# A change to a kernel

A Trainium2 kernel in raw Bass. Each change is traced through the code before it is run; then its result is given, and at the end why.

## The inputs

From the reference program:

~~~python
kernel_name = 'mk_prb_d1_jaxref_r8_8d8976'
~~~

The reference program's inputs, by name, type and shape:

~~~text
L0_attn_x: float32 [16, 256, 128]
L0_attn_Wq: float32 [1024, 128]
L0_attn_Wk: float32 [1024, 128]
L0_attn_Wv: float32 [1024, 128]
L0_attn_Wa: float32 [1024, 128]
L0_attn_ba: float32 [1024]
L0_attn_Wb: float32 [16, 128]
L0_attn_bb: float32 [16]
L0_attn_Wg: float32 [16, 128]
L0_attn_bg: float32 [16]
L0_attn_WaR: float32 [1024, 128]
L0_attn_baR: float32 [1024]
L0_attn_Wo: float32 [128, 1024]
L0_attn_ln_w: float32 [128]
L0_attn_ln_b: float32 [128]
L0_ffn_w1_w: float32 [512, 128]
L0_ffn_w1_s: float32 [512]
L0_ffn_w2_w: float32 [512, 128]
L0_ffn_w2_s: float32 [512]
L0_ffn_h1_w: float32 [512, 512]
L0_ffn_h1_s: float32 [512]
L0_ffn_h2_w: float32 [512, 512]
L0_ffn_h2_s: float32 [512]
L0_ffn_w3_w: float32 [128, 512]
L0_ffn_w3_s: float32 [128]
~~~

## The kernel

This version passes the check below. Parts that the changes do not touch are left out, as marked.

~~~python
import math
from contextlib import ExitStack
import numpy as np
import concourse.bass as bass
from concourse import mybir
F32 = mybir.dt.float32
I32 = mybir.dt.int32
ALU = mybir.AluOpType
ACT = mybir.ActivationFunctionType
AX = mybir.AxisListType
P = 128
B, T, DM = 16, 256, 128
H, DH = 16, 64
DI = H * DH
HID = 512
# ... lines 16 to 32 left out
FFN_TOK = 512
GROUPS = B * T // FFN_TOK
LANE_STEPS = 2 * (BASE - 1) + 1
OPS = 6
# ... lines 37 to 43 left out
SEMAPHORES = {
    "ld_const": "constants loaded", "ld_x0": "x of the first group loaded", "ld_x": "x of the other groups loaded",
    "ld_up": "weights and scales of FFN's first layer loaded", "ld_h1": "those of the second", "ld_h2": "those of the third", "ld_w3": "those of the last",
# ... lines 47 to 51 left out
    "up_ps": "up and gate products of 128 hidden units", "silu_sb": "silu of the gate", "h1_sb": "hidden layer 1",
    "g1_ps": "products of layer 2", "g1_sb": "their gelu", "g2_ps": "products of layer 3", "g2_sb": "their gelu",
    "down_ps": "down products", "down_used": "they are scaled", "ffn_added": "acc holds them",
# ... lines 55 to 84 left out
    out[:, M_ID:M_ID + P] = r == c
    out[:, M_BD:M_BD + P] = (r // DH) == (c // DH)
    s, t = r % C, np.arange(C)[None, :]
    for kind, strict in enumerate((1, 0, 1)):
        out[:, M_TRI + kind * C:M_TRI + (kind + 1) * C] = s + strict <= t
    for i in range(2):
        out[:, M_Z0 + i * BASE:M_Z0 + (i + 1) * BASE] = (r // SUB % 2 == i) & (r % SUB < BASE)
    out[:, M_Z1:M_Z1 + SUB] = r % C < SUB
    return out
def delta_rule_layer(nc, x, win, woT, wbg_in, bbg_in, nb_in, lnw, lnb,
                     w1T, w2T, h1T, h2T, w3T, s1, s2, sh1, sh2, s3, consts, out):
    ctx = ExitStack()
    with ctx:
        def sb(name, cols, dt=F32, rows=P):
            return ctx.enter_context(nc.sbuf_tensor(name, [rows, cols], dt))
        bank = [ctx.enter_context(nc.psum_tensor(f"bank{i}", [P, 512], F32)) for i in range(8)]
        s = {name: ctx.enter_context(nc.semaphore(name)) for name in SEMAPHORES}
        cst = sb("cst", NCONST)
        small = sb("small", 4)
        xhT = sb("xhT", B * T)
        nba = sb("nba", 4 * QD)
        lnp = sb("lnp", 2)
        bbg = sb("bbg", 4 * QD)
        acc = sb("acc", B * T)
        betas = sb("betas", NM * NQ)
        wbg = sb("wbg", 2 * H)
        ident = cst[:, M_ID:M_ID + P]
        def v3(ap, a):
            return ap.rearrange("p (a c) -> p a c", a=a)
        def v4(ap, a, b):
            return ap.rearrange("p (a b c) -> p a b c", a=a, b=b)
        block = ctx.enter_context(nc.Block())
        with ExitStack() as px:
            def sx(name, cols):
                return px.enter_context(nc.sbuf_tensor(name, [P, cols], F32))
            xa = sx("xa", B * T)
            xc = sx("xc", B * T)
            sq = sx("sq", B * T)
        def ring(name, n, cols):
            return [sb(f"{name}{i}", cols) for i in range(n)]
        AS = ring("AS", 3, NCH * 2 * 3 * C)
        AR = ring("AR", 3, NCH * 2 * 2 * C)
        rst = sb("rst", 2 * T)
        XF = sb("XF", NM * C)
        lane_x = sb("lane_x", LANE_W)
# ... lines 130 to 135 stand in the diff
                return pa.enter_context(nc.sbuf_tensor(name, [P, cols], F32))
            hw1 = sa("hw1", 4 * HID)
            hw2 = sa("hw2", 4 * HID)
            w3 = sa("w3", 4 * DM)
            hA = sa("hA", 4 * FFN_TOK)
            hB = sa("hB", 4 * FFN_TOK)
            dn = sa("dn", FFN_TOK)
            s3b = sa("s3b", DM)
            sc = sa("sc", 16)
            w1 = sa("w1", HID)
            w2 = sa("w2", HID)
            st = sa("st", 4 * NBLK)
            behind = sa("behind", LATE_COLS - (8 * HID + 4 * DM + 9 * FFN_TOK + DM + 16 + 2 * HID + 4 * NBLK))
            bsum = sa("bsum", 16 * NQ)
            xnT = sa("xnT", B * T)
            silu = sa("silu", 4 * FFN_TOK)
        with ExitStack() as pb:
            def sbb(name, cols, rows=P):
                return pb.enter_context(nc.sbuf_tensor(name, [rows, cols], F32))
            def ringb(name, n, cols):
                return [sbb(f"{name}{i}", cols) for i in range(n)]
            KQF_late = [sbb(f"KQF{i}", 10 * (T - C)) for i in (2, 3)]
            vt_late = [sbb("vt3", 2 * T)]
            kendT = ringb("kendT", 2, 4 * (T - C))
            Zf = ringb("Zf", 2, NM * C)
            Xc = sbb("Xc", NM * SUB)
            P1 = Xc
            Sst = ringb("Sst", 2, P)
            Rst = ringb("Rst", 2, P)
            wS = ringb("wS", 2, P)
            yS = ringb("yS", 2, P)
            wR = ringb("wR", 2, P)
            yR = ringb("yR", 2, P)
            rS = ringb("rS", 2, P)
            oS = sbb("oS", 2 * T)
            KQF = ringb("KQF", 2, 10 * (T - C)) + KQF_late
            vt = ringb("vt", 3, 2 * T) + vt_late
            q = sbb("q", 2 * T)
            n2 = sbb("n2", 2 * T)
            kn = sbb("kn", 2 * T)
            ksq = kn
            ea1 = sbb("ea1", 2 * (T - C))
            dk = sbb("dk", 4 * T + 2 * T + NM)
            cum = sbb("cum", 4 * T)
            erel = sbb("erel", 4 * T)
# ... lines 181 to 193 left out
        PA0, PA1, PR0, PR1, IV, SB, RB, OB = bank
# ... lines 195 to 212 left out
        def _(sp):
            def tiles(t, lo, hi):
                return t[:, lo * DM:hi * DM].rearrange("p (n m) -> p n m", n=hi - lo), x[lo * P:hi * P, :].rearrange("(n p) m -> p n m", p=P)
            sp.dma_start(*tiles(xa, 0, 4)).then_inc(s["ld_x0"], 16)
            sp.dma_start(w1[:, :], w1T).then_inc(s["ld_up"], 16)
            sp.dma_start(sc[:, 0:4], s1).then_inc(s["ld_up"], 16)
            sp.dma_start(sc[:, 4:8], s2).then_inc(s["ld_up"], 16)
            sp.dma_start(v3(hw1[:, :], 4), h1T.rearrange("(k p) n -> p k n", p=P)).then_inc(s["ld_h1"], 16)
            sp.dma_start(sc[:, 8:12], sh1).then_inc(s["ld_h1"], 16)
            sp.dma_start(v3(hw2[:, :], 4), h2T.rearrange("(k p) n -> p k n", p=P)).then_inc(s["ld_h2"], 16)
            sp.dma_start(sc[:, 12:16], sh2).then_inc(s["ld_h2"], 16)
            sp.dma_start(v3(w3[:, :], 4), w3T.rearrange("(k p) n -> p k n", p=P)).then_inc(s["ld_w3"], 16)
# ... lines 225 to 310 left out
        def _(pe):
            def turn(i, src, gr):
# ... lines 313 to 316 left out
                for j in range(4):
                    n = 4 * gr + j
                    ins = pe.transpose(bank[7][:, j * P:(j + 1) * P], src[:, n * P:(n + 1) * P], ident)
# ... lines 320 to 326 left out
            def beta_gamma(half):
# ... lines 328 to 331 left out
                for n in range(half * 32, half * 32 + 32):
                    for h in range(2):
                        ins = pe.matmul(bank[7][hd[h], (n % 32) * 16:(n % 32 + 1) * 16], xhT[:, n * C:(n + 1) * C], wbg[:, h * H:(h + 1) * H], start=True, stop=True)
                ins.then_inc(s["bg_ps"], 1)
            def first_layer(g):
# ... lines 337 to 339 left out
                for o in range(4):
# ... lines 341 to 343 left out
                    tok = xnT[:, g * FFN_TOK:(g + 1) * FFN_TOK]
                    pe.matmul(bank[2 * (o % 2)][:, :], w1[:, o * P:(o + 1) * P], tok, start=True, stop=True)
                    pe.matmul(bank[2 * (o % 2) + 1][:, :], w2[:, o * P:(o + 1) * P], tok, start=True, stop=True).then_inc(s["up_ps"], 1)
            def second_layer(g):
                if g == 0:
                    pe.wait_ge(s["ld_h1"], 16 * 2)
                for o in range(4):
                    if o < 2 and g:
                        pe.wait_ge(s["g2_sb"], 4 * g - 2 + o + 1)
                    if o >= 2:
                        pe.wait_ge(s["g1_sb"], 4 * g + o - 1)
                    for k in range(4):
                        if o == 0:
                            pe.wait_ge(s["h1_sb"], 4 * g + k + 1)
                        ins = pe.matmul(bank[4 + o % 2][:, :], hw1[:, k * HID + o * P:k * HID + (o + 1) * P], hA[:, k * FFN_TOK:(k + 1) * FFN_TOK], start=(k == 0), stop=(k == 3))
                    ins.then_inc(s["g1_ps"], 1)
            def third_layer(g):
                if g == 0:
                    pe.wait_ge(s["ld_h2"], 16 * 2)
                for o in range(4):
                    pe.wait_ge(s["g1_sb"], 4 * g + 3 + (o > 0))
                    if o >= 2:
                        pe.wait_ge(s["g2_sb"], 4 * g + o - 1)
                    for k in range(4):
                        if o == 0 and k == 3:
                            pe.wait_ge(s["g1_sb"], 4 * g + 4)
                        ins = pe.matmul(bank[4 + o % 2][:, :], hw2[:, k * HID + o * P:k * HID + (o + 1) * P], hB[:, k * FFN_TOK:(k + 1) * FFN_TOK], start=(k == 0), stop=(k == 3))
                    ins.then_inc(s["g2_ps"], 1)
            def last_layer(g):
                if g == 0:
                    pe.wait_ge(s["ld_w3"], 16 * 2)
                else:
                    pe.wait_ge(s["down_used"], g)
                for tb in range(4):
                    for k in range(4):
                        if tb == 0:
                            pe.wait_ge(s["g2_sb"], 4 * g + k + 1)
                        ins = pe.matmul(bank[6][:, tb * P:(tb + 1) * P], hA[:, k * FFN_TOK + tb * P:k * FFN_TOK + (tb + 1) * P], w3[:, k * DM:(k + 1) * DM], start=(k == 0), stop=(k == 3))
                ins.then_inc(s["down_ps"], 1)
            turn_xn(0)
            for g in range(GROUPS):
                first_layer(g)
                if g == GROUPS - 1:
                    break
                if 1 <= g <= 2:
                    turn_xn(3 * g - 1)
                elif 3 <= g <= 5:
                    turn_xh(3 * g - 9)
                elif g == 6:
                    beta_gamma(1)
                second_layer(g)
                if 1 <= g <= 2:
# ... lines 396 to 401 stand in the diff
                elif 3 <= g <= 4:
                    turn_xh(3 * g - 7)
                elif g == 5:
                    beta_gamma(0)
# ... lines 406 to 427 stand in the diff
                return wts[n // B % 2][:, kind * 256 + p * P:kind * 256 + (p + 1) * P]
            def project_kq(n):
                need(pe, "w_loaded", (n // B + 1) * 16)
                need(pe, "kn", n)
                need(pe, "vt_sb", n)
                for p in range(2):
                    ins = pe.matmul(PA0[:, p * T:(p + 1) * T], wcol(n, 1, p), xh(n), start=True, stop=True)
                ins.then_inc(s["k_ps"], 1)
# ... lines 436 to 471 stand in the diff
                    for h in range(2):
# ... lines 473 to 481 stand in the diff
                dst = (PR0, PR1)[g % 2]
                need(pe, "kp", n + 1)
                need(pe, "qq", n + 1)
                need(pe, "kdiag", n + 1)
                need(pe, "kfar", n + 1)
                need(pe, "pr_sb", OPS * n + g - 1)
                for ci, c in enumerate(chunks):
                    for p in range(2):
                        m = (y * 2 + p) * NCH + c
                        o = (ci * 2 + p) * kinds * C
                        for i in range(2):
                            for h in range(2):
                                rhs = v3(kq[hd[h], :], 5)[:, kq_first:kq_first + kinds, p * T + c * C + i * SUB:p * T + c * C + (i + 1) * SUB]
                                ins = pe.matmul(v3(dst[hd[h], o:o + kinds * C], kinds)[:, :, i * SUB:(i + 1) * SUB],
                                                Kt[hd[h], m * 96 + i * SUB:m * 96 + i * SUB + C], rhs, start=True, stop=True)
                ins.then_inc(s["pr_ps"], 1)
            def level0_nx(n):
                need(pe, "x_in", (n + 1) * 4 * 16)
                need(pe, "n_sb", 2 * n + 2)
                need(pe, "z1", n)
                need(pe, "acc_add", n - 1)
                if n == 0:
                    pe.wait_ge(s["ffn_added"], GROUPS)
                for y in range(2):
                    for c in range(NCH):
                        for p in range(2):
                            m = y * 2 * NCH + c * 2 + p
                            for h in range(2):
                                ins = pe.matmul(IV[hd[h], m * SUB:(m + 1) * SUB], prod(n, y, c, p, 0)[hd[h], :],
                                                v4(XF[hd[h], :], NM, 2)[:, m, :, 0:BASE], start=True, stop=True)
                ins.then_inc(s["nx0"], 1)
            def level0_zd(n):
                need(pe, "p0_sb", n + 1)
                need(pe, "zt", n + 1)
                for m in range(NM):
                    for h in range(2):
                        ins = pe.matmul(IV[hd[h], m * SUB:(m + 1) * SUB], P0[hd[h], m * C:(m + 1) * C],
                                        v4(Zf[n % 2][hd[h], :], NM, 2)[:, m, :, BASE:], start=True, stop=True)
                ins.then_inc(s["zd0"], 1)
            def level1_nx(n):
                need(pe, "xc", n + 1)
                for y in range(2):
                    for c in range(NCH):
                        for p in range(2):
# ... lines 526 to 634 left out
            def project_out(n):
# ... lines 636 to 639 left out
                for b in range(2):
                    for p in range(2):
                        ins = pe.matmul(IV[:, b * DM:(b + 1) * DM], oS[:, p * T + b * P:p * T + (b + 1) * P], wo[:, p * DM:(p + 1) * DM],
# ... lines 643 to 710 left out
                    s_p(k - 1, 2)
                if d:
                    level0_nx(k)
                if e:
                    r_w(k - 1, 2)
                if a:
                    project_a(k + 3)
                if e:
                    s_w(k - 1, 3)
                if d:
                    level0_zd(k)
                if e:
                    r_y(k - 1, 2)
                    s_y(k - 1, 3)
                    r_o(k - 1, 1)
                if a:
                    project_r(k + 3)
                if d:
                    level1_nx(k)
            for k in range(-3, LAST + 3):
                body(k)
        @block.vector
        def _(dve):
            chain = [0]
            def link(ins):
                chain[0] += 1
                ins.then_inc(s["dve_link"], 1)
                dve.wait_ge(s["dve_link"], chain[0])
            def norm(i, src, cen, tmp, dst, lo, hi):
                def n3(t):
                    return t[:, lo * DM:hi * DM].rearrange("p (n m) -> p n m", n=hi - lo)
                def bc(col):
                    return col.unsqueeze(2).to_broadcast([P, hi - lo, DM])
                mean, var, std, rstd = (st[:, k * NBLK + lo:k * NBLK + hi] for k in range(4))
                link(dve.tensor_reduce(mean, n3(src), axis=AX.X, op=ALU.add))
                link(dve.tensor_scalar(mean, mean, 1.0 / DM, None, ALU.mult))
                link(dve.tensor_tensor(n3(cen), n3(src), bc(mean), ALU.subtract))
                link(dve.tensor_tensor(n3(tmp), n3(cen), n3(cen), ALU.mult))
                link(dve.tensor_reduce(var, n3(tmp), axis=AX.X, op=ALU.add))
                dve.tensor_scalar(var, var, 1.0 / DM, None, ALU.mult).then_inc(s["stat_ready"], 1)
                dve.wait_ge(s["rstd_sq"], i + 1)
                link(dve.reciprocal(rstd, std))
                dve.tensor_tensor(n3(dst), n3(cen), bc(rstd), ALU.mult).then_inc(s["xn_ready"], 1)
            def hidden(g):
# ... lines 755 to 763 stand in the diff
                dve.wait_ge(s["bg_ps"], half + 1)
                dve.tensor_tensor(v3(bsum[:, half * 512:(half + 1) * 512], 32), v3(bank[7][:, :], 32),
                                  bbg[:, :].unsqueeze(1).to_broadcast([P, 32, 4 * QD]), ALU.add).then_inc(s["bg_add"], 1)
            def add_ffn(g):
                dve.wait_ge(s["ld_w3"], 16 * 2)
                dve.wait_ge(s["down_ps"], g + 1)
                dve.tensor_tensor(v3(dn[:, :], 4), v3(bank[6][:, :], 4), s3b[:, :].unsqueeze(1).to_broadcast([P, 4, DM]), ALU.mult).then_inc(s["down_used"], 1)
                dve.wait_ge(s["down_used"], g + 1)
                dve.wait_ge(s["acc_init"], 1)
                av = acc[:, g * FFN_TOK:(g + 1) * FFN_TOK]
                dve.tensor_tensor(av, av, dn[:, :], ALU.add).then_inc(s["ffn_added"], 1)
            dve.memset(small[:, 0:1], 1.0)
            dve.memset(small[:, 1:2], 0.5 * NORM_SHIFT * math.log(2.0))
            dve.memset(small[:, 2:3], EPS).then_inc(s["consts_set"], 1)
            dve.wait_ge(s["ld_x0"], 16)
            norm(0, xa, xc, sq, xc, 0, 4)
            dve.wait_ge(s["ld_up"], 16 * 4)
            for g in range(GROUPS):
                hidden(g)
                if g == 0:
                    dve.wait_ge(s["ld_x"], 16)
                    norm(1, xa, xc, sq, xc, 4, NBLK)
                    dve.wait_ge(s["xn_ready"], 2)
                    dve.tensor_tensor(acc[:, :], xa[:, :], xc[:, :], ALU.add).then_inc(s["acc_init"], 1)
                elif g == 1:
                    dve.wait_ge(s["acc_init"], 1)
                    norm(2, xc, sq, xa, sq, 0, NBLK)
                    dve.wait_ge(s["ld_small"], 16 * 6)
                    dve.wait_ge(s["root_set"], 1)
                    dve.memset(small[:, 3:4], LN_FLOOR)
                    dve.tensor_scalar(nba[:, :], nba[:, :], -1.0, None, ALU.mult).then_inc(s["nba"], 1)
# ... lines 795 to 801 stand in the diff
            dve.wait_ge(s["ready"], 1)
            cum_m = cum[:, :].rearrange("p (m i t) -> p m i t", m=NM, i=2)
            def clamp_s(n):
                need(dve, "ea_sb", n + 1)
                dve.tensor_scalar(ea[:, 0:2 * T], ea[:, 0:2 * T], EXP_MAX, None, ALU.min).then_inc(s["cl_s"], 1)
            def clamp_r(n):
                need(dve, "er_sb", n + 1)
                dve.tensor_scalar(ea[:, 2 * T:], ea[:, 2 * T:], EXP_MAX, None, ALU.min).then_inc(s["cl_r"], 1)
            def norm_k(n):
                need(dve, "rn_sb", n + 1)
                need(dve, "kfull", n)
                need(dve, "kfar", n)
                dve.scalar_tensor_tensor(out=kn[:, :], in0=n2[:, :], scalar=RN_MAX, in1=PA0[:, :], op0=ALU.min, op1=ALU.mult).then_inc(s["kn"], 1)
            def running_sums(n, y):
                need(dve, ("ls_sb", "lr_sb")[y], n + 1)
                if y == 0:
                    need(dve, "e_full", n)
# ... lines 819 to 824 stand in the diff
                dve.tensor_tensor(dk[:, 0:4 * T].rearrange("p (g t) -> p g t", t=SUB), cv,
                                  cv[:, :, MID:MID + 1].to_broadcast([P, 2 * NM, SUB]), ALU.subtract).then_inc(s["dm"], 1)
            def both(t):
                return t[:, :].unsqueeze(1).to_broadcast([P, 2, 2 * T])
            def scale_blocks(n, y):
                need(dve, "pr_sb", OPS * n + (NCH, OPS)[y])
                nv = (AS, AR)[y][n % 3][:, :].rearrange("p (c r k t) -> p c r k t", c=NCH, r=2, t=C)[:, :, :, 0, :]
                bv = betas[:, n * NM + y * 8:n * NM + y * 8 + 8].rearrange("p (r c) -> p c r", r=2).unsqueeze(3).to_broadcast([P, NCH, 2, C])
                dve.tensor_tensor(nv, nv, bv, ALU.mult).then_inc(s["n_sb"], 1)
            def own_half(n):
                need(dve, "e_k", n + 1)
                need(dve, "kn", n + 1)
                need(dve, "pr_ps", OPS * n)
                need(dve, "kend", n)
                for y in range(2):
                    ins = dve.tensor_tensor(v4(Kt[:, y * 8 * 96:(y + 1) * 8 * 96], 8, 3)[:, :, 0:3:2, :], v4(ek[:, y * 2 * T:(y + 1) * 2 * T], 8, 2), v4(kn[:, :], 8, 2), ALU.mult)
                ins.then_inc(s["kdiag"], 1)
            def operands_k(n):
                need(dve, "e_rel", n + 1)
                need(dve, "kn", n + 1)
                need(dve, "pr_ps", OPS * n)
                dve.tensor_tensor(v3(kq[:, :], 5)[:, 0:4:3, :], v3(erel[:, :], 2), both(kn), ALU.mult).then_inc(s["kk"], 1)
            def operands_q(n):
                need(dve, "e_rel", n + 1)
                need(dve, "q_sb", n + 1)
                need(dve, "pr_ps", OPS * n)
                dve.tensor_tensor(v3(kq[:, :], 5)[:, 1:5:3, :], v3(erel[:, :], 2), both(q), ALU.mult).then_inc(s["qq"], 1)
            def operands_prev(n):
                need(dve, "kk", n + 1)
                kv = v3(kq[:, :], 5)
                dve.scalar_tensor_tensor(out=kv[:, 2], in0=ea[:, 0:2 * T], scalar=1.0, in1=kv[:, 0], op0=ALU.add, op1=ALU.mult).then_inc(s["kp"], 1)
            def mask_products(n, g):
                need(dve, "pr_ps", OPS * n + g + 1)
                src = (PR0, PR1)[g % 2]
                if g < NCH:
                    dst, kinds, reps = AS[n % 3][:, g * 6 * C:(g + 1) * 6 * C], 3, 2
                else:
# ... lines 862 to 872 stand in the diff
                need(dve, "zt", n + 1)
                mask = v3(cst[:, M_Z0:M_Z0 + SUB].bitcast(I32), 2).unsqueeze(1).to_broadcast([P, NM, 2, BASE])
                src = v4(IV[:, :], NM, 2)
                zv = Zf[n % 2][:, :].rearrange("p (m i e t) -> p m i e t", m=NM, i=2, e=2)[:, :, :, 1, :]
                dve.copy_predicated(zv, mask, src).then_inc(s["z0"], 1)
            def turn_level0(n):
                need(dve, "z0", n + 1)
                need(dve, "nx1", n)
                dve.transpose(v3(Xc[:, :], NM), v3(Zf[n % 2][:, :], NM)[:, :, 0:SUB]).then_inc(s["xc"], 1)
            def level1(n):
                need(dve, "zd1", n + 1)
                mask = cst[:, M_Z1:M_Z1 + SUB].bitcast(I32).unsqueeze(1).to_broadcast([P, NM, SUB])
                dve.copy_predicated(v3(Zf[n % 2][:, :], NM)[:, :, SUB:], mask, v3(IV[:, :], NM)).then_inc(s["z1"], 1)
            def turn_keys(n):
                need(dve, "k_in", (n + 1) * 4 * 16)
                need(dve, "rs_ps", 3 * (n - 1))
                dve.transpose(v4(kendT[n % 2][:, :], 12, 2).rearrange("p m i d -> p i m d"), v4(kend_in[:, :], 2, 12)).then_inc(s["kT"], 1)
            def s_right(n, c):
                need(dve, "sw_ps", 3 * n + c)
                dve.tensor_tensor(wS[c % 2][:, :], vt[n % RING][:, c * P:(c + 1) * P], SB[:, 0:P], ALU.subtract).then_inc(s["sw_sb"], 1)
            def s_state(n, c):
                need(dve, "ss_ps", 3 * n + c + 1)
                if c == 0:
                    dve.tensor_copy(Sst[1][:, :], SB[:, 2 * P:3 * P]).then_inc(s["ss_sb"], 1)
                else:
                    need(dve, "ss_sb", 3 * n + c)
                    need(dve, "e_full", n + 1)
                    for p in range(2):
                        ins = dve.scalar_tensor_tensor(out=pc(Sst[(c + 1) % 2], p), in0=pc(Sst[c % 2], p), scalar=dec[n % RING][:, p * NCH + c:p * NCH + c + 1],
                                                       in1=SB[:, 2 * P + p * DH:2 * P + (p + 1) * DH], op0=ALU.mult, op1=ALU.add)
                    ins.then_inc(s["ss_sb"], 1)
            def s_clip(n, c):
                need(dve, "sp_ps", 4 * n + c + 1)
                left = SB[:, 3 * P:4 * P]
                dve.tensor_tensor(left, vt[n % RING][:, c * P:(c + 1) * P], left, ALU.subtract).then_inc(s["sr_sub"], 1)
                need(dve, "sr_sub", 4 * n + c + 1)
                dve.tensor_scalar(rS[c % 2][:, :], left, 1.0, -1.0, ALU.min, ALU.max).then_inc(s["r_sb"], 1)
            def r_right(n, c):
                need(dve, "rw_ps", 3 * n + c)
                need(dve, "r_sb", 4 * n + c + 1)
                dve.tensor_tensor(wR[c % 2][:, :], rS[c % 2][:, :], RB[:, 0:P], ALU.subtract).then_inc(s["rw_sb"], 1)
            def r_state(n, c):
                need(dve, "rs_ps", 3 * n + c + 1)
                if c == 0:
# ... lines 917 to 1028 left out
        def _(pool):
# ... lines 1030 to 1036 left out
            def against_state(n):
# ... lines 1038 to 1042 left out
                if n == 2:
                    pool.wait_ge(s["ffn_added"], GROUPS)
# ... lines 1045 to 1053 left out
            def far_half(n):
                need(pool, "e_k", n + 1)
                need(pool, "kn", n + 1)
                need(pool, "pr_ps", OPS * n)
# ... lines 1058 to 1097 left out
            pool.wait_ge(s["h1_sb"], 4 * GROUPS)
# ... lines 1099 to 1102 left out
        def _(act):
            act.dma_start(cst[:, :], consts).then_inc(s["ld_const"], 16)
            act.dma_start(w2[:, :], w2T).then_inc(s["ld_up"], 16)
            act.dma_start(xa[:, 4 * DM:].rearrange("p (n m) -> p n m", n=NBLK - 4), x[4 * P:, :].rearrange("(n p) m -> p n m", p=P)).then_inc(s["ld_x"], 16)
# ... lines 1107 to 1110 left out
                act.activation(st[:, 2 * NBLK + lo:2 * NBLK + hi], st[:, NBLK + lo:NBLK + hi], ACT.Sqrt, bias=small[:, 2:3]).then_inc(s["rstd_sq"], 1)
            def keep_xn(gr):
                act.wait_ge(s["xnT_ps"], gr + 1)
                act.activation(xnT[:, gr * 512:(gr + 1) * 512], bank[7][:, :], ACT.Copy).then_inc(s["xnT_sb"], 1)
            def keep_xh(gr):
                act.wait_ge(s["ld_small"], 16 * 6)
                act.wait_ge(s["xnT_ps"], 8 + gr + 1)
                act.activation(xhT[:, gr * 512:(gr + 1) * 512], bank[7][:, :], ACT.Identity, scale=lnp[:, 0:1], bias=lnp[:, 1:2]).then_inc(s["xnT_sb"], 1)
            def squash(half):
                act.wait_ge(s["bg_add"], half + 1)
                src = bsum[:, half * 512:(half + 1) * 512].rearrange("p (b c g r) -> p g b c r", b=B // 2, c=NCH, g=QD)
                dst = betas[:, :].rearrange("p (g b r c) -> p g b c r", g=QD, b=B, r=4)
                for g in range(QD):
                    ins = act.activation(dst[:, g, half * (B // 2):(half + 1) * (B // 2)], src[:, g], ACT.Sigmoid)
                if half:
                    ins.then_inc(s["bg_ready"], 1)
            def silus(g):
                for o in range(4):
                    act.wait_ge(s["up_ps"], 4 * g + o + 1)
                    act.activation(silu[:, o * FFN_TOK:(o + 1) * FFN_TOK], bank[2 * (o % 2)][:, :], ACT.Silu, scale=sc[:, o:o + 1]).then_inc(s["silu_sb"], 1)
            def gelus(g, layer):
                for o in range(4):
                    act.wait_ge(s[("g1_ps", "g2_ps")[layer]], 4 * g + o + 1)
                    act.activation((hB, hA)[layer][:, o * FFN_TOK:(o + 1) * FFN_TOK], bank[4 + o % 2][:, :], ACT.Gelu,
                                   scale=sc[:, 8 + 4 * layer + o:9 + 4 * layer + o]).then_inc(s[("g1_sb", "g2_sb")[layer]], 1)
                    if g < 2 and layer == 1 and o == g:
                        roots(g + 1, *((4, NBLK) if g == 0 else (0, NBLK)))
            roots(0, 0, 4)
            keep_xn(0)
            act.wait_ge(s["ld_up"], 16 * 4)
            for g in range(GROUPS):
                silus(g)
                if 1 <= g <= 2:
                    keep_xn(3 * g - 1)
                elif 3 <= g <= 5:
                    keep_xh(3 * g - 9)
                if g == 0:
                    act.wait_ge(s["ld_h1"], 16 * 2)
                if g == GROUPS - 1:
                    squash(1)
                    break
                gelus(g, 0)
                if 1 <= g <= 2:
                    keep_xn(3 * g)
                elif 3 <= g <= 5:
# ... lines 1156 to 1161 stand in the diff
                if g <= 2:
                    keep_xn(3 * g + 1)
                elif 3 <= g <= 4:
                    keep_xh(3 * g - 7)
            act.wait_ge(s["h1_sb"], 4 * GROUPS)
            act.wait_ge(s["ready"], 1)
# ... lines 1168 to 1176 stand in the diff
            def squares(n):
                need(act, "k_ps", n + 1)
                for name in ("kfull", "kfar", "kdiag", "kk"):
                    need(act, name, n)
                act.activation(ksq[:, :], PA0[:, :], ACT.Square).then_inc(s["k_sq"], 1)
            def copy_q(n):
                need(act, "q_ps", n + 1)
                need(act, "qq", n)
                need(act, "kfull", n)
                act.activation(q[:, :], PA1[:, :], ACT.Copy).then_inc(s["q_sb"], 1)
            def gate(n, y):
                need(act, ("a_ps", "r_ps")[y], n + 1)
                if y == 0:
                    need(act, "kp", n)
                    need(act, "kfull", n)
                for p in range(2):
# ... lines 1193 to 1200 stand in the diff
                act.activation(v3(ea1[:, :], 2), v3(ea[:, 0:2 * T], 2)[:, :, C:], ACT.Identity, bias=small[:, 0:1]).then_inc(s["ea1"], 1)
            def log_decay(n, y):
                need(act, ("cl_s", "cl_r")[y], n + 1)
                need(act, "zd0", n - 2)
                o = slice(y * 2 * T, (y + 1) * 2 * T)
                act.activation(dk[:, o], ea[:, o], ACT.Ln, bias=small[:, 0:1]).then_inc(s[("ls_sb", "lr_sb")[y]], 1)
            def norms(n):
                need(act, "n2_ps", n + 1)
                need(act, "kn", n)
                act.activation(n2[:, :], PA1[:, :], ACT.Ln, scale=float(2 ** NORM_SHIFT), bias=small[:, 3:4]).then_inc(s["rn_ln"], 1)
                need(act, "rn_ln", n + 1)
                act.activation(n2[:, :], n2[:, :], ACT.Exp, scale=-0.5, bias=small[:, 1:2]).then_inc(s["rn_sb"], 1)
            def copy_v(n):
                need(act, "v_ps", n + 1)
                need(act, "sr_sub", 4 * (n - RING + 1))
                if n == 3:
                    act.wait_ge(s["ffn_added"], GROUPS)
                act.activation(vt[n % RING][:, :], PA1[:, :], ACT.Copy).then_inc(s["vt_sb"], 1)
            def from_begin(n):
                need(act, "cum", 2 * n + 2)
                need(act, "kfull", n)
                need(act, "ss_sb", 3 * (n - RING + 1))
                need(act, "rs_sb", 3 * (n - RING + 1))
                act.activation(dec[n % RING][:, :], v3(cum[:, :], NM)[:, :, C - 1], ACT.Exp, scale=-1.0)
                act.activation(v3(efull[:, :], 4), v3(cum[:, :], 4)[:, :, C:], ACT.Exp, scale=-1.0).then_inc(s["e_full"], 1)
            def from_anchor(n):
                need(act, "dm", n + 1)
                need(act, "kp", n)
                need(act, "qq", n)
                act.activation(erel[:, :], dk[:, 0:4 * T], ACT.Exp, scale=-1.0).then_inc(s["e_rel"], 1)
            def to_anchor(n):
                need(act, "dm", n + 1)
                need(act, "dfar", n + 1)
                need(act, "kdiag", n)
                need(act, "kend", n)
                act.activation(ek[:, :], dk[:, :], ACT.Exp).then_inc(s["e_k"], 1)
            def to_end(n):
                need(act, "kdiag", n + 1)
                need(act, "kfar", n + 1)
                need(act, "k_out", n * 16)
                for m in range(4):
                    for c in range(3):
                        o = (m * NCH + c) * 96 + SUB
                        ins = act.activation(v4(kend[:, :], 2, 12)[:, :, m * 3 + c], v3(Kt[:, o:o + C], 2), ACT.Copy,
                                             scale=ek[:, 6 * T + m * NCH + c:6 * T + m * NCH + c + 1])
# ... lines 1246 to 1251 left out
            def level1(n):
                need(act, "nx1", n + 1)
                if n == 0:
                    act.wait_ge(s["ffn_added"], GROUPS)
# ... lines 1256 to 1264 left out
                    from_anchor(k + 2)
                    gate_inverse(k + 2)
                if a:
                    copy_q(k + 3)
                if d:
                    level0(k)
                if a:
                    gate(k + 3, 0)
                    log_decay(k + 3, 0)
                    squares(k + 3)
                if d:
                    level1(k)
                if a:
                    gate(k + 3, 1)
                    log_decay(k + 3, 1)
                    norms(k + 3)
                if e:
                    copy_out(k - 1)
                if b:
                    to_end(k + 2)
                if a:
                    from_begin(k + 3)
                    to_anchor(k + 3)
            load_ln_exp()
            for k in range(-3, LAST + 3):
                body(k)
def kernel(**inputs):
    import concourse.bacc as _bacc
    from concourse import mybir as _mybir
    from concourse.bass_utils import run_bass_kernel_spmd as _run
    a = {k.removeprefix("L0_"): np.asarray(w) for k, w in inputs.items()}
    arrays = {
        "x": a["attn_x"].reshape(B * T, DM),
        "win": np.concatenate(
            [a[f"attn_{w}"].reshape(QD, 4 * DH, DM).transpose(0, 2, 1) for w in ("Wq", "Wk", "Wa", "WaR")]
            + [a["attn_Wv"].reshape(QD, 2, 2, DH, DM).transpose(0, 4, 2, 1, 3).reshape(QD, DM, 4 * DH)], axis=2).reshape(QD * DM, WCOLS),
        "woT": a["attn_Wo"].T,
        "wbg": np.stack([a["attn_Wb"], a["attn_Wg"]]).reshape(2, QD, 2, 2, DM).transpose(4, 3, 1, 0, 2).reshape(DM, 2 * H),
        "bbg": np.stack([a["attn_bb"], a["attn_bg"]]).reshape(2, QD, 2, 2).transpose(3, 1, 0, 2).reshape(2, 4 * QD),
        "nb": np.stack([a["attn_ba"].reshape(QD, 2, P), a["attn_baR"].reshape(QD, 2, P)], axis=1).transpose(3, 0, 1, 2).reshape(P, 4 * QD),
        "lnw": a["attn_ln_w"].reshape(DM, 1), "lnb": a["attn_ln_b"].reshape(DM, 1),
        "w1T": a["ffn_w1_w"].T, "w2T": a["ffn_w2_w"].T, "h1T": a["ffn_h1_w"].T, "h2T": a["ffn_h2_w"].T,
        "w3T": a["ffn_w3_w"].T,
        **{n: a[k].reshape(HID // P, P).T for n, k in (("s1", "ffn_w1_s"), ("s2", "ffn_w2_s"), ("sh1", "ffn_h1_s"), ("sh2", "ffn_h2_s"))},
# ... lines 1309 to 1315 stand in the diff
        feed[f"in_{name}"] = w
        args.append(nc.dram_tensor(f"in_{name}", w.shape, _mybir.dt.from_np(w.dtype), kind="ExternalInput").ap())
    out = nc.dram_tensor("out_y", (B * T, DM), F32, kind="ExternalOutput").ap()
    delta_rule_layer(nc, *args, out)
    r = _run(nc, [feed], core_ids=[0])
    return r.results[0]["out_y"].reshape(B, T, DM)
~~~

## The check

Each version is built for the chip and then run in the instruction-level simulator with its race detector on. The run must end, and the outputs must be finite and agree with the reference within bounds. A version can fail by a data race, a semaphore race, a deadlock, NaN or inf, wrong values, a read of memory that it has not written, or a refusal by the build. The simulator fills memory that was never written with NaN and refuses most reads of bytes that still belong to an earlier tile.

## Change 1, to the kernel above

~~~diff
--- before.py
+++ after.py
@@ -130,6 +130,7 @@
         lane_id = sb("lane_id", BASE * BASE)
         wts = ring("wt", 2, WCOLS)
         wo = sb("wo", 2 * DM)
+        hC = sb("hC", 4 * FFN_TOK)
         ea = sb("ea", 4 * T)
         with ExitStack() as pa:
             def sa(name, cols):
@@ -396,6 +397,8 @@
                     turn_xn(3 * g)
                 elif 3 <= g <= 5:
                     turn_xh(3 * g - 8)
+                if g == GROUPS - 2:
+                    continue
                 third_layer(g)
                 if g <= 2:
                     turn_xn(3 * g + 1)
@@ -406,22 +409,32 @@
                 last_layer(g)
             pe.wait_ge(s["h1_sb"], 4 * GROUPS)
             pe.wait_ge(s["bg_add"], 2)
-            pe.wait_ge(s["down_used"], GROUPS - 1)
+            pe.wait_ge(s["down_used"], GROUPS - 2)
             def late_second(o):
+                pe.wait_ge(s["g2_sb"], 4 * (GROUPS - 1))
+                if o == 2:
+                    pe.wait_ge(s["down_used"], GROUPS - 1)
                 for k in range(4):
-                    ins = pe.matmul(bank[4 + o][:, :], hw1[:, k * HID + o * P:k * HID + (o + 1) * P], hA[:, k * FFN_TOK:(k + 1) * FFN_TOK], start=(k == 0), stop=(k == 3))
+                    ins = pe.matmul(bank[4 + o][:, :], hw1[:, k * HID + o * P:k * HID + (o + 1) * P], hC[:, k * FFN_TOK:(k + 1) * FFN_TOK], start=(k == 0), stop=(k == 3))
                 ins.then_inc(s["g1_ps"], 1)
-            def late_third(o):
-                pe.wait_ge(s["g1_sb"], 4 * GROUPS)
+            def late_third(g, o):
+                pe.wait_ge(s["g1_sb"], 4 * g + 4)
                 for k in range(4):
                     ins = pe.matmul(bank[4 + o][:, :], hw2[:, k * HID + o * P:k * HID + (o + 1) * P], hB[:, k * FFN_TOK:(k + 1) * FFN_TOK], start=(k == 0), stop=(k == 3))
                 ins.then_inc(s["g2_ps"], 1)
-            def late_last(tb):
-                pe.wait_ge(s["g2_sb"], 4 * GROUPS)
-                for k in range(4):
-                    ins = pe.matmul(bank[6][:, tb * P:(tb + 1) * P], hA[:, k * FFN_TOK + tb * P:k * FFN_TOK + (tb + 1) * P], w3[:, k * DM:(k + 1) * DM], start=(k == 0), stop=(k == 3))
-                if tb == 3:
-                    ins.then_inc(s["down_ps"], 1)
+            def late_last(g):
+                pe.wait_ge(s["g2_sb"], 4 * g + 4)
+                for tb in range(4):
+                    for k in range(4):
+                        ins = pe.matmul(bank[6][:, tb * P:(tb + 1) * P], hA[:, k * FFN_TOK + tb * P:k * FFN_TOK + (tb + 1) * P], w3[:, k * DM:(k + 1) * DM], start=(k == 0), stop=(k == 3))
+                ins.then_inc(s["down_ps"], 1)
+            def late_piece(n, o):
+                if n == 0:
+                    late_third(GROUPS - 2, o)
+                elif n == 1:
+                    late_second(o)
+                elif n == 2:
+                    late_third(GROUPS - 1, o)
             def xh(n):
                 return xhT[:, (n % B) * T:(n % B + 1) * T]
             def wcol(n, kind, p):
@@ -436,36 +449,24 @@
                 for p in range(2):
                     ins = pe.matmul(PA1[:, p * T:(p + 1) * T], wcol(n, 0, p), xh(n), start=True, stop=True)
                 ins.then_inc(s["q_ps"], 1)
-                if n == 0:
-                    late_second(0)
-                elif n == 1:
-                    late_third(0)
+                late_piece(n, 0)
             def project_a(n):
                 need(pe, "q_sb", n + 1)
                 for p in range(2):
                     ins = pe.matmul(PA1[:, p * T:(p + 1) * T], wcol(n, 2, p), xh(n), start=True, stop=True)
                 ins.then_inc(s["a_ps"], 1)
-                if n == 0:
-                    late_second(1)
-                elif n == 1:
-                    late_third(1)
+                late_piece(n, 1)
             def norms(n):
                 need(pe, "k_sq", n + 1)
                 need(pe, "er_sb", n + 1)
                 pe.matmul(PA1[:, :], cst[:, M_BD:M_BD + P], ksq[:, :], start=True, stop=True).then_inc(s["n2_ps"], 1)
-                if n == 0:
-                    late_second(3)
-                elif n == 1:
-                    late_third(3)
+                late_piece(n, 3)
             def project_r(n):
                 need(pe, "ea_sb", n + 1)
                 for p in range(2):
                     ins = pe.matmul(PA1[:, p * T:(p + 1) * T], wcol(n, 3, p), xh(n), start=True, stop=True)
                 ins.then_inc(s["r_ps"], 1)
-                if n == 0:
-                    late_second(2)
-                elif n == 1:
-                    late_third(2)
+                late_piece(n, 2)
             def project_v(n):
                 need(pe, "rn_ln", n + 1)
                 for c in range(NCH):
@@ -473,9 +474,10 @@
                         ins = pe.matmul(PA1[hd[h], c * P:(c + 1) * P], xh(n)[:, c * C:(c + 1) * C], wts[n // B % 2][:, 4 * 256 + h * P:4 * 256 + (h + 1) * P],
                                         start=True, stop=True)
                 ins.then_inc(s["v_ps"], 1)
-                if n == 1:
-                    for tb in range(4):
-                        late_last(tb)
+                if n == 0:
+                    late_last(GROUPS - 2)
+                elif n == 2:
+                    late_last(GROUPS - 1)
             def products(n, g):
                 y, chunks = (0, (g,)) if g < NCH else (1, (2 * (g - NCH), 2 * (g - NCH) + 1))
                 kinds, kq_first = (3, 0) if y == 0 else (2, 3)
@@ -755,9 +757,9 @@
                 for o in range(4):
                     n = 4 * g + o
                     dve.wait_ge(s["silu_sb"], n + 1)
-                    if g:
+                    if 0 < g < GROUPS - 1:
                         dve.wait_ge(s["down_ps"], g)
-                    dve.scalar_tensor_tensor(out=hA[:, o * FFN_TOK:(o + 1) * FFN_TOK], in0=bank[2 * (o % 2) + 1][:, :], scalar=sc[:, 4 + o:5 + o],
+                    dve.scalar_tensor_tensor(out=(hC if g == GROUPS - 1 else hA)[:, o * FFN_TOK:(o + 1) * FFN_TOK], in0=bank[2 * (o % 2) + 1][:, :], scalar=sc[:, 4 + o:5 + o],
                                              in1=silu[:, o * FFN_TOK:(o + 1) * FFN_TOK], op0=ALU.mult, op1=ALU.mult).then_inc(s["h1_sb"], 1)
             def add_bias(half):
                 dve.wait_ge(s["ld_small"], 16 * 6)
@@ -795,7 +797,7 @@
                 elif g == 6:
                     add_bias(0)
                     add_bias(1)
-                if g < GROUPS - 1:
+                if g < GROUPS - 2:
                     add_ffn(g)
             dve.wait_ge(s["h1_sb"], 4 * GROUPS)
             dve.wait_ge(s["bg_ready"], 1)
@@ -819,6 +821,8 @@
                     need(dve, "dfar", n)
                 o = slice(y * 2 * T, (y + 1) * 2 * T)
                 dve.tensor_tensor_scan(cum[:, o], rst[:, :], dk[:, o], 0.0, ALU.mult, ALU.add).then_inc(s["cum"], 1)
+                if n == 1 and y == 0:
+                    add_ffn(GROUPS - 2)
             def from_anchors(n):
                 need(dve, "cum", 2 * n + 2)
                 cv = cum[:, :].rearrange("p (g t) -> p g t", t=SUB)
@@ -862,11 +866,12 @@
                     dst, kinds, reps = AR[n % 3][:, (g - NCH) * 8 * C:(g - NCH + 1) * 8 * C], 2, 4
                 mask = cst[:, M_TRI:M_TRI + kinds * C].bitcast(I32).unsqueeze(1).to_broadcast([P, reps, kinds * C])
                 dve.copy_predicated(v3(dst, reps), mask, v3(src[:, 0:reps * kinds * C], reps)).then_inc(s["pr_sb"], 1)
-                if n == 0 and g == OPS - 1:
-                    add_ffn(GROUPS - 1)
             def turn_inverse(n):
                 need(dve, "x_in", (n + 1) * 4 * 16)
                 need(dve, "ry_ps", 4 * (n - 1))
+                if n == 0:
+                    add_ffn(GROUPS - 1)
+                    dve.wait_ge(s["ffn_added"], GROUPS)
                 dve.transpose(Zf[n % 2][:, :], XF[:, :]).then_inc(s["zt"], 1)
             def level0(n):
                 need(dve, "zd0", n + 1)
@@ -1156,6 +1161,8 @@
                     keep_xh(3 * g - 8)
                 elif g == 6:
                     squash(0)
+                if g == GROUPS - 2:
+                    continue
                 if g == 0:
                     act.wait_ge(s["ld_h2"], 16 * 2)
                 gelus(g, 1)
@@ -1168,9 +1175,9 @@
             act.wait_ge(s["nba"], 1)
             def load_ln_exp():
                 act.add_instruction(mybir.InstLoadActFuncSet(act_func_set_id=LN_EXP_SET, name=nc.get_next_instruction_name()))
-            def late_gelus(layer):
+            def late_gelus(g, layer):
                 for o in range(4):
-                    act.wait_ge(s[("g1_ps", "g2_ps")[layer]], 4 * (GROUPS - 1) + o + 1)
+                    act.wait_ge(s[("g1_ps", "g2_ps")[layer]], 4 * g + o + 1)
                     act.activation((hB, hA)[layer][:, o * FFN_TOK:(o + 1) * FFN_TOK], bank[4 + o][:, :], ACT.Gelu,
                                    scale=sc[:, 8 + 4 * layer + o:9 + 4 * layer + o]).then_inc(s[("g1_sb", "g2_sb")[layer]], 1)
                 load_ln_exp()
@@ -1193,8 +1200,8 @@
                     col = (n // B) * 4 + y * 2 + p
                     ins = act.activation(ea[:, (y * 2 + p) * T:(y * 2 + p + 1) * T], PA1[:, p * T:(p + 1) * T], ACT.Exp, scale=-1.0, bias=nba[:, col:col + 1])
                 ins.then_inc(s[("ea_sb", "er_sb")[y]], 1)
-                if n < 2 and y == 1:
-                    late_gelus(n)
+                if n < 3 and y == 1:
+                    late_gelus(GROUPS - 1 if n else GROUPS - 2, n != 1)
             def gate_inverse(n):
                 need(act, "cl_s", n + 1)
                 need(act, "kfull", n)
@@ -1309,7 +1316,7 @@
         "s3": a["ffn_w3_s"],
         "consts": constant_tiles().reshape(P, NCONST),
     }
-    nc = _bacc.Bacc("TRN2", target_bir_lowering=False, num_devices=1, dynamic_dma_scratch_size=8192)
+    nc = _bacc.Bacc("TRN2", target_bir_lowering=False, num_devices=1, dynamic_dma_scratch_size=1024)
     feed, args = {}, []
     for name, w in arrays.items():
         w = np.ascontiguousarray(w)
~~~

### Trace

1. The hunks in order.
- `hC`, 2048 fp32 columns, is a new persistent buffer.
- PE leaves the loop of group 6 after its second layer.
- `late_second`, `late_third(g, o)` and `late_last(g)` are rewritten over banks 4 to 7, hA, hB, hC, `g1_*`, `g2_*` and `down_*`.
- `late_piece` is called in `project_kq`, `project_a`, `norms` and `project_r`.
- `late_last` runs in `project_v(0)` and `project_v(2)`.
- `hidden(7)` writes hC and drops its `down_ps` wait.
- `add_ffn(6)` moves to `running_sums(1, 0)`, and `add_ffn(7)` moves to `turn_inverse(0)` with a wait.
- ACT skips the second gelu of group 6, and `late_gelus` now serves n = 0, 1, 2.
- The DMA scratch falls from 8192 to 1024.

2. Space. hC takes 4*512*4 = 8192 bytes per partition. If the scratch number counts bytes per partition, 7168 return and net growth is 1024 bytes. The whole total cannot be formed, since several allocations are left out. hC is allocated before `pa`, so the phase overlays move together and hC shares bytes with neither phase. Whether Pool issues DMAs that need the larger scratch is in left-out lines. The loads printed on SP and ACT need none, because the Trainium skill's DMA page gives the SBUF descriptor ring to SWDGE only.

3. Is hC written before it is read? `hidden(7)` picks hC for o = 0..3 and reaches `h1_sb` = 32. PE waits `h1_sb` >= 4 * GROUPS = 32 before any late piece. The first read is in `late_second(0)` at n = 1. Written and ordered.

4. The dropped `down_ps` wait. For g = 7 the old wait protected hA against `last_layer(6)`. hC has no earlier reader. For g = 6 the condition `0 < g < 7` still holds and waits `down_ps` >= 6, reached by groups 0 to 5. Keeping a wait for 7 would have blocked, since `late_last(6)` comes after `h1_sb` = 32; the condition excludes it.

5. Counts. Second layers 0..6 give `g1_ps` = 28 in the loop; third layers 0..5 give `g2_ps` = 24. At n = 0, `late_third(6, o)` raises `g2_ps` to 28 and ACT calls `late_gelus(6, True)`, waiting for 25..28. At n = 1, `late_second` raises `g1_ps` to 32 and ACT calls `late_gelus(7, False)`, waiting for 29..32. At n = 2, `late_third(7, o)` raises `g2_ps` to 32 and ACT uses layer 1 again. Projections at other n find no branch. All counts meet.

6. Banks at n = 0. `late_third(6, o)` waits `g1_sb` >= 28, so ACT has left banks 4 and 5. Bank 6 held group 5's down product; `down_used` >= GROUPS - 2 = 6 covers its read. Bank 7 is covered by `bg_add` >= 2. `late_last(6)` waits `g2_sb` >= 28, so ACT has finished banks 4 to 7 before PE rewrites bank 6.

7. Banks at n = 1 and 2. `late_second` waits `g2_sb` >= 28. Bank 6 has the new down product, and for o = 2 the wait `down_used` >= 7 orders DVE's read. Piece 3 uses bank 7, already free. At n = 2, `late_third(7, o)` waits `g1_sb` >= 32, after ACT read every layer 2 bank. `late_last(7)` waits 32 on `g2_sb`. No bank conflict here.

8. Buffers. Could ACT overwrite hA while `late_last(6)` reads it? ACT waits `g2_ps` >= 29, from a matmul issued after `late_last(6)`; the TensorE page says matmuls complete in program order. hB is rewritten after `g1_ps` >= 29, behind the readers of group 6. First write of gelu 6 into hA follows `g1_ps` = 28, the end of the second layer's reads. Closed.

9. Does `down_used` >= 7 deadlock PE? `project_r(1)` raises `r_ps` before piece 2 waits. `add_ffn(6)` follows `running_sums(1, 0)`, which needs `ls_sb` >= 2, from `gate(1, 0)`, from `a_ps`. That product was issued earlier. `down_ps` = 7 comes from `project_v(0)`. The printed end of PE's body has `project_r(k + 3)` after everything but `level1_nx`. DVE's order of calls is left out; the printed dependencies make no cycle.

10. The later `add_ffn(7)`. It waits `down_ps` >= 8 from `project_v(2)`. `level0_nx(0)` waits `ffn_added` >= 8, and ahead of `add_ffn(7)` `turn_inverse(0)` needs only `x_in` and `ry_ps` 4 * (0 - 1), the latter trivially met. `level0_nx` is not needed for either. If `project_v(2)` stands ahead of `level0_nx(0)`, no PE cycle arises; its call is in left-out lines.

11. Pool waits `ffn_added` >= 8 in `against_state(2)`. `x_in` of n = 0 must not depend on Pool work behind that wait, and DVE must not place a need of `far_half(2)` before `turn_inverse(0)`. Those orders are left out. This is the main deadlock question and stays open without evidence for a cycle.

12. Overlay. With C = 64, T = 256 and NM = 16, KQF2 starts on hw1, kendT on w3 and hA, and Zf on hA and hB. KQF2, vt3 and the level0/level1 writers wait for `ffn_added` 8. Zf[0] is behind the added `dve.wait_ge(s["ffn_added"], GROUPS)`, following the down products. `turn_keys(0)` writes kendT[0] with only `k_in`; it relies on DVE order behind `add_ffn(7)`. Its place is left out; a call before `turn_inverse(0)` would race with w3 and hA.

13. `dn` RAW. `add_ffn` keeps `down_used` >= g + 1 between its two instructions, so 7 and 8 are matched singly. Values are the same sums per token block, and `acc` slices of groups 6 and 7 are disjoint.

14. Weighing. Counts, banks and buffer hand-overs close on printed lines. The riskiest new access is the kept use of hA and w3 until `project_v(2)`, closed for Zf by the wait in `turn_inverse`. The remaining risks are `turn_keys(0)` and Pool's wait, both on unseen order. The forecast is a pass, with a hang or race as the alternatives.

Verdict before the run: it passes the check (chance of passing: 66 in 100).

### Result

The version passed the check. It also gave the right result on a Trainium2 chip.

## Why change 1 passed

A near version failed with a data race:

~~~text
RaceCondition: Single-core race (core 0)
WRITE(Zf0) without proper synchronization with prior op READ(hA) which is PE instruction #807, but this WRITE is only synchronized with PE instructions through #803.
Prior Instruction I-3457 :  PE Matmult out=[dt.float32@bank6_set:[[512, 128], [1, 128]]] in=[dt.float32@w3_set+384:[[512, 128], [1, 128]], dt.float32@hA_set+1536:[[2048, 128], [1, 128]]] start_tensor_calc=False stop_tensor_calc=True tile_size=(128, 128) tile_position=(0, 0) 
Current Instruction I-34549 : DVE StreamTranspose wait:S[x_in]>=64 out=[dt.float32@Zf0_set:[[1024, 128], [1, 1024]]] in=[dt.float32@XF_set:[[1024, 128], [1, 1024]]]  update:S[zt]++1
~~~

From that version to this one:

~~~diff
--- before.py
+++ after.py
@@ -844,6 +844,4 @@
                     ins = dve.tensor_tensor(v4(Kt[:, y * 8 * 96:(y + 1) * 8 * 96], 8, 3)[:, :, 0:3:2, :], v4(ek[:, y * 2 * T:(y + 1) * 2 * T], 8, 2), v4(kn[:, :], 8, 2), ALU.mult)
                 ins.then_inc(s["kdiag"], 1)
-                if n == 2:
-                    add_ffn(GROUPS - 1)
             def operands_k(n):
                 need(dve, "e_rel", n + 1)
@@ -872,4 +870,7 @@
                 need(dve, "x_in", (n + 1) * 4 * 16)
                 need(dve, "ry_ps", 4 * (n - 1))
+                if n == 0:
+                    add_ffn(GROUPS - 1)
+                    dve.wait_ge(s["ffn_added"], GROUPS)
                 dve.transpose(Zf[n % 2][:, :], XF[:, :]).then_inc(s["zt"], 1)
             def level0(n):
~~~

The easiest break is the reuse of hA's bytes. `late_last(GROUPS - 1)` now runs in `project_v(2)`, while `Zf` lies over those bytes. Counting columns, KQF (3840), `vt3` (512) and kendT (1536) put Zf0 at 5888; hA starts at 4608, so Zf0 begins at hA column 1280.

The line that holds is the `add_ffn(GROUPS - 1)` placed inside `turn_inverse(0)`. Its `down_ps` >= 8 comes from the last matmul of `project_v(2)`, so every read of hA is complete before `dve.transpose(Zf[n % 2]...)`. `ffn_added` >= 8 also waits out DVE's own last add.

In the near version, `add_ffn(GROUPS - 1)` stood in `own_half(2)`, and the transpose carried only `x_in`. The message pairs it with a `late_last` matmul at tb = 0, k = 3, reading hA+1536. That is the first hA read of the product to touch Zf0. DVE was ordered only through #803, four matmuls earlier, so probably `own_half(2)` came after `turn_inverse(0)` on DVE. The group is likely 7, since the message does not name it.

The earlier kernel had `add_ffn(GROUPS - 1)` in `mask_products(0, 5)`, with the down product already in `project_v(1)`. The rule comes from the code's overlay and the message: a writer on another engine over overlapping buffers needs a semaphore path from the last reader.

The trace in hindsight. The forecast was right. Step 12 decided it, naming the overlay of Zf on hA and the wait in `turn_inverse(0)`.

Step 12 is too broad in "the level0/level1 writers wait for `ffn_added` 8": ACT's printed `level1` has that wait at n = 0, but DVE's printed `level0` waits `zd0` and `zt`, and its `level1` waits `zd1`. Those two DVE writers are ordered indirectly, since PE's `level0_nx(0)` holds the `ffn_added` wait. The other counts recompute.

Steps 2, 9, 10, 11 and 12 rested partly on left-out lines. The clean run settles, for the simulator, the space, the Pool hang doubt and the race doubt on `turn_keys(0)`. The chip run gave the right result, which by itself proves no ordering.

To carry over. When the last use of a buffer is moved later in a phase overlay, lay out the columns of both phases and check that the first overlapping writer waits for that last reader in its own function or behind a wait in a call that stands ahead of it on its engine's queue, not in a call whose place on the queue may come later.
